# Tensor Engine ordering of the attention score products: each product set split in two, with two new semaphores and a re-ordered PE turn loop

A Trainium2 kernel in raw Bass, reviewed for correctness before it was run.

## The reference

~~~python
import numpy as np
import jax
import jax.numpy as jnp
def _softmax(x, axis=-1):
    return jax.nn.softmax(x, axis=axis)
def _gelu(x):
    return jax.nn.gelu(x, approximate=True)
def _silu(x):
    return jax.nn.silu(x)
def _sigmoid(x):
    return jax.nn.sigmoid(x)
def _layernorm(x, axis=-1, eps=1e-05):
    m = jnp.mean(x, axis=axis, keepdims=True)
    v = jnp.var(x, axis=axis, keepdims=True)
    return (x - m) / jnp.sqrt(v + eps)
def _scatter_add(tgt, idx, src, axis=0):
    return tgt.at[idx].add(src)
def _segment_sum(src, seg, n):
    return jax.ops.segment_sum(src, seg, n)
kernel_name = 'mk_seq_postln_d1_jaxref_r8_f9eae1'
def setup_inputs(seed: int=0):
    np.random.seed(seed)
    _w = jnp.asarray
    def _L0_attn_setup():
        import jax, jax.numpy as jnp
        import numpy as np
        import math
        B, S, HID = (2, 500, 128)
        H, W, STRIDE = (16, 64, 32)
        D = HID // H
        key = jax.random.key(seed)
        ks = jax.random.split(key, 10)
        std = 0.02
        inp = {'hidden_states': jax.random.normal(ks[0], (B, S, HID), dtype=jnp.float32), 'Wq': jax.random.normal(ks[1], (HID, HID), dtype=jnp.float32) * std, 'bq': jnp.zeros((HID,), dtype=jnp.float32), 'Wk': jax.random.normal(ks[2], (HID, HID), dtype=jnp.float32) * std, 'bk': jnp.zeros((HID,), dtype=jnp.float32), 'Wv': jax.random.normal(ks[3], (HID, HID), dtype=jnp.float32) * std, 'bv': jnp.zeros((HID,), dtype=jnp.float32), 'Wo': jax.random.normal(ks[4], (HID, HID), dtype=jnp.float32) * std, 'bo': jnp.zeros((HID,), dtype=jnp.float32), 'pos_bias': jax.random.normal(ks[5], (H, W, W), dtype=jnp.float32) * std}
        return inp
    _L0_attn_in = _L0_attn_setup()
    def _L0_ffn_setup():
        import jax, jax.numpy as jnp
        import numpy as np
        TOP_K = 2
        key = jax.random.key(seed)
        k0, k1, k2, k3, k4 = jax.random.split(key, 5)
        B, S, D, H, E = (4, 256, 128, 256, 8)
        x = jax.random.normal(k0, (B, S, D), dtype=jnp.float32)
        router_w = jax.random.normal(k1, (E, D), dtype=jnp.float32) * D ** (-0.5)
        w_gate = jax.random.normal(k2, (E, D, H), dtype=jnp.float32) * D ** (-0.5)
        w_up = jax.random.normal(k3, (E, D, H), dtype=jnp.float32) * D ** (-0.5)
        w_down = jax.random.normal(k4, (E, H, D), dtype=jnp.float32) * H ** (-0.5)
        return {'x': x, 'router_w': router_w, 'w_gate': w_gate, 'w_up': w_up, 'w_down': w_down}
    _L0_ffn_in = _L0_ffn_setup()
    _d = {'L0_attn_hidden_states': _L0_attn_in['hidden_states'], 'L0_attn_Wq': _L0_attn_in['Wq'], 'L0_attn_bq': _L0_attn_in['bq'], 'L0_attn_Wk': _L0_attn_in['Wk'], 'L0_attn_bk': _L0_attn_in['bk'], 'L0_attn_Wv': _L0_attn_in['Wv'], 'L0_attn_bv': _L0_attn_in['bv'], 'L0_attn_Wo': _L0_attn_in['Wo'], 'L0_attn_bo': _L0_attn_in['bo'], 'L0_attn_pos_bias': _L0_attn_in['pos_bias'], 'L0_ffn_router_w': _L0_ffn_in['router_w'], 'L0_ffn_w_gate': _L0_ffn_in['w_gate'], 'L0_ffn_w_up': _L0_ffn_in['w_up'], 'L0_ffn_w_down': _L0_ffn_in['w_down']}
    _x0 = _d['L0_attn_hidden_states']
    _d['L0_attn_hidden_states'] = jax.random.normal(jax.random.fold_in(jax.random.key(seed), 1), (32, 256, 128), dtype=_x0.dtype)
    del _x0
    return _d
def reference(L0_attn_hidden_states, L0_attn_Wq, L0_attn_bq, L0_attn_Wk, L0_attn_bk, L0_attn_Wv, L0_attn_bv, L0_attn_Wo, L0_attn_bo, L0_attn_pos_bias, L0_ffn_router_w, L0_ffn_w_gate, L0_ffn_w_up, L0_ffn_w_down):
    def _L0_attn_ref(hidden_states, Wq, bq, Wk, bk, Wv, bv, Wo, bo, pos_bias):
        import jax, jax.numpy as jnp
        import numpy as np
        import math
        B, S, HID = (2, 500, 128)
        H, W, STRIDE = (16, 64, 32)
        D = HID // H
        Bb, Ss, Hid = hidden_states.shape
        scale = 1.0 / math.sqrt(D)
        def split_heads(x):
            return x.reshape(Bb, Ss, H, D).transpose(0, 2, 1, 3)
        q = split_heads(hidden_states @ Wq + bq)
        k = split_heads(hidden_states @ Wk + bk)
        v = split_heads(hidden_states @ Wv + bv)
        n_win = (Ss - W) // STRIDE + 1
        starts = jnp.arange(n_win) * STRIDE
        idx = starts[:, None] + jnp.arange(W)
        qw = q[:, :, idx]
        kw = k[:, :, idx]
        vw = v[:, :, idx]
        scores = jnp.einsum('bhnqd,bhnkd->bhnqk', qw, kw) * scale + pos_bias[None, :, None]
        probs = jax.nn.softmax(scores, axis=-1)
        ow = jnp.einsum('bhnqk,bhnkd->bhnqd', probs, vw)
        flat = idx.reshape(-1)
        merged = jnp.zeros((Bb, H, Ss, D), dtype=ow.dtype).at[:, :, flat].add(ow.reshape(Bb, H, -1, D))
        counts = jnp.zeros((Ss,), dtype=jnp.float32).at[flat].add(1.0)
        ls = Ss - W
        qt, kt, vt = (q[:, :, ls:], k[:, :, ls:], v[:, :, ls:])
        st = jnp.einsum('bhqd,bhkd->bhqk', qt, kt) * scale + pos_bias[None]
        ot = jnp.einsum('bhqk,bhkd->bhqd', jax.nn.softmax(st, axis=-1), vt)
        merged = merged.at[:, :, ls:].add(ot)
        counts = counts.at[ls:].add(1.0)
        merged = merged / jnp.clip(counts, 1.0, None)[None, None, :, None]
        ctx = merged.transpose(0, 2, 1, 3).reshape(Bb, Ss, Hid)
        return ctx @ Wo + bo
    def _L0_ffn_ref(x, router_w, w_gate, w_up, w_down):
        import jax, jax.numpy as jnp
        import numpy as np
        TOP_K = 2
        B, S, D = x.shape
        E = router_w.shape[0]
        xt = x.reshape(-1, D)
        logits = xt @ router_w.T
        topk_vals, topk_idx = jax.lax.top_k(logits, TOP_K)
        g = jax.nn.sigmoid(topk_vals)
        g = g / (g.sum(axis=-1, keepdims=True) + 1e-10)
        out = jnp.zeros_like(xt)
        for e in range(E):
            ge = jnp.sum(jnp.where(topk_idx == e, g, jnp.zeros_like(g)), axis=-1)
            h = jax.nn.silu(xt @ w_gate[e]) * (xt @ w_up[e])
            out = out + ge[:, None] * (h @ w_down[e])
        return out.reshape(B, S, D)
    x = L0_attn_hidden_states
    x = _layernorm(x + _L0_attn_ref(x, L0_attn_Wq, L0_attn_bq, L0_attn_Wk, L0_attn_bk, L0_attn_Wv, L0_attn_bv, L0_attn_Wo, L0_attn_bo, L0_attn_pos_bias), axis=-1)
    x = _layernorm(x + _L0_ffn_ref(x, L0_ffn_router_w, L0_ffn_w_gate, L0_ffn_w_up, L0_ffn_w_down), axis=-1)
    return x
_drawn_inputs = setup_inputs
def setup_inputs(seed=0):
    import zlib
    import numpy as np
    out = dict(_drawn_inputs(seed))
    spreads = {'L0_attn_bq': (0.0, 0.8),
     'L0_attn_bk': (0.0, 2.0),
     'L0_attn_bv': (0.0, 0.1),
     'L0_attn_bo': (0.0, 0.1)}
    factors = {'L0_attn_Wq': 7.716, 'L0_attn_Wk': 7.525, 'L0_attn_pos_bias': 26.638}
    for name, (base, spread) in spreads.items():
        noise = np.random.default_rng([zlib.crc32(name.encode()), seed]).standard_normal(out[name].shape)
        drawn = base * np.exp(spread * noise) if base else spread * noise
        out[name] = jnp.asarray(drawn.astype(out[name].dtype))
    for name, factor in factors.items():
        out[name] = (out[name] * factor).astype(out[name].dtype)
    return out
~~~

## The kernel before

This version failed with a data race:

~~~text
PsumBankConflict: PSUM bank conflict (core 0): PE WRITE(score_ps) and the earlier PE WRITE(score_ps) both use PSUM bank 2, partitions 0-31, and nothing orders them: the earlier instruction is PE instruction #29 and engine PE is only synchronized with PE instructions through #6. PSUM collision: two Tensor Engine matmuls from different row tiles (stationary operands at SBUF partitions 0 and 64, tiling mode 32x64) write the same PSUM bank quadrant (partitions 0-63 and 0-63) without ordering. The PE array runs different row tiles of one tiling mode concurrently; on trn2 this is NRT error 1004 (PSUM_COLLISION) at 4 or more fp32 columns per matmul and silently wrong sums at 1-2 columns. Order the two with a semaphore wait, or put them on different banks. (neuron-cc's scheduler fences such pairs, in a pass concourse does not run; Tile serializes the accesses to each PSUM bank.)
Prior Instruction I-1521 :  PE Matmult out=[dt.float32@score_ps_set+192:[[1024, 64], [1, 64]]] in=[dt.float16@stack_set+3584:[[8192, 32], [1, 64]], dt.float16@stack_set+1536:[[8192, 32], [1, 64]]] start_tensor_calc=False stop_tensor_calc=False tile_size=(32, 64) tile_position=(0, 0) 
Current Instruction I-1525 :  PE Matmult out=[dt.float32@score_ps_set+256:[[1024, 64], [1, 64]]] in=[dt.float16@stack_set+526336:[[8192, 32], [1, 64]], dt.float16@stack_set+524288:[[8192, 32], [1, 64]]] start_tensor_calc=False stop_tensor_calc=False tile_size=(32, 64) tile_position=(64, 0) 
~~~

~~~python
from contextlib import ExitStack
import concourse.bass as bass
from concourse import mybir
F32 = mybir.dt.float32
F16 = mybir.dt.float16
BF16 = mybir.dt.bfloat16
U32 = mybir.dt.uint32
ALU = mybir.AluOpType
ACT = mybir.ActivationFunctionType
AX_X = mybir.AxisListType.X
P = 128
B, S, DM = 32, 256, 128
H, W, STRIDE = 16, 64, 32
D = DM // H
E, HID = 8, 256
EPS = 1e-5
SCALE = 1.0 / float(D) ** 0.5
STEPS = B // 2
TOK = 2 * S
TT = TOK // P
G = 4
C = 4
UNITS = [(0, 64), (128, 192), (256, 320), (384, 448), (32, 96), (288, 352), (160, 416)]
NU = len(UNITS)
SHARES = [(1.0, 0.5), (0.5, 0.5), (0.5, 1.0 / 3.0), (2.0 / 3.0, 1.0)]
TURNS = NU + 2
AHEAD = {5: [0], 6: [1, 2], 7: [3, 4], 8: [5, 6]}
def share(first_token):
    w = (first_token % S) // STRIDE
    return 0 if w == 0 else 3 if w == 6 else 2 if w == 5 else 1
def place(j, g):
    return (j % 2) * 8 + (j // 2) * 4 + g
def build(nc, x, wq, bq, wk, bk, wv, bv, wo, bo, bias, bias_t, rw_t, wg, wu, wd, out):
    NT = B * S // P
    x1_dram = nc.dram_tensor("x1_dram", (B * S, DM), F32, kind="Internal").ap()
    scratch = nc.dram_tensor("scratch", (2, 2, 4, C, D * G, TOK), F16, kind="Internal").ap()
    x_steps = x.rearrange("b s d -> (b s) d").rearrange("(i t p) d -> i p t d", t=TT, p=P)
    x1_steps = x1_dram.rearrange("(i t p) d -> i p t d", t=TT, p=P)
    x1_tiles = x1_dram.rearrange("(t p) d -> t p d", p=P)
    out_tiles = out.rearrange("b s d -> (b s) d").rearrange("(t p) d -> t p d", p=P)
    with ExitStack() as ctx:
        def sb(name, shape, dt=F32):
            return ctx.enter_context(nc.sbuf_tensor(name, shape, dt))
        def sem(name):
            return ctx.enter_context(nc.semaphore(name))
        bank = [ctx.enter_context(nc.psum_tensor(f"bank{i}", [P, 512], F32)) for i in range(2)]
        score_ps = ctx.enter_context(nc.psum_tensor("score_ps", [P, 2, 512], F32))
        scoret_ps = ctx.enter_context(nc.psum_tensor("scoret_ps", [P, 2, 512], F32))
        o_ps = ctx.enter_context(nc.psum_tensor("o_ps", [P, 512], F32))
        ctx_ps = ctx.enter_context(nc.psum_tensor("ctx_ps", [P, 512], F32))
        ident = sb("ident", [P, P])
        fold_f = sb("fold_f", [P, P])
        fold = sb("fold", [P, P], F16)
        half = sb("half", [2, P], BF16)
        diag = sb("diag", [P, 4, 64])
        minus_half = sb("minus_half", [P, TT])
        w_q, w_k, w_v, w_o = (sb(n, [P, P]) for n in ("w_q", "w_k", "w_v", "w_o"))
        b_q, b_k, b_v, b_qs = (sb(n, [P, 1]) for n in ("b_q", "b_k", "b_v", "b_qs"))
        b_o = sb("b_o", [P, P])
        bias_f = sb("bias_f", [P, 2, 1024])
        bias_hl = sb("bias_hl", [P, 2, 1024], F16)
        x_sb = sb("x_sb", [P, 2, TT, P])
        xb_sb = sb("xb_sb", [P, 2, TT, P])
        xt_sb = sb("xt_sb", [P, TOK])
        qk_f = sb("qk_f", [P, 2, TOK])
        qk_hl = sb("qk_hl", [P, 2, 2, TOK], F16)
        stack = sb("stack", [P, 2, 2, G, TOK], F16)
        v_sb = sb("v_sb", [P, 2, NU, H, 2, D + 1])
        neg_max = sb("neg_max", [P, 2, NU, H])
        maxt_sb = sb("maxt_sb", [NU * H, P], BF16)
        max_rows = sb("max_rows", [2, 2, NU * H, 64], BF16)
        prob = sb("prob", [P, 2, 1024])
        recip = sb("recip", [P, 8, 2])
        o_sb = sb("o_sb", [P, 2, 2, 8, D])
        ctxt_sb = sb("ctxt_sb", [P, TOK])
        res = sb("res", [P, TT, P])
        stats = sb("stats", [P, TT, 6])
        mean_var = sb("mean_var", [P, TT, 2])
        ve = sb("ve", [P, TT])
        rstd = sb("rstd", [P, TT])
        x1_sb = sb("x1_sb", [P, 2, TT, P])
        consts_in = sem("consts_in")
        bias_in = sem("bias_in")
        made = sem("made")
        constants = sem("constants")
        bqs_ready = sem("bqs_ready")
        dve_made = sem("dve_made")
        x_in = sem("x_in")
        xt_ps = sem("xt_ps")
        xt_ready = sem("xt_ready")
        proj_ps = sem("proj_ps")
        proj_sb = sem("proj_sb")
        halves = sem("halves")
        xb_ready = sem("xb_ready")
        scratched = sem("scratched")
        stacked = sem("stacked")
        s_ready, max_done = sem("s_ready"), sem("max_done")
        maxt_ps, maxt_ready, rows_in = sem("maxt_ps"), sem("maxt_ready"), sem("rows_in")
        st_ready, exp_done, pv_done = sem("st_ready"), sem("exp_done"), sem("pv_done")
        recip_done, norm_done = sem("recip_done"), sem("norm_done")
        ctx_done, ctxt_ready, wo_ps = sem("ctx_done"), sem("ctxt_ready"), sem("wo_ps")
        res_done, stats_done, mv_done = sem("res_done"), sem("stats_done"), sem("mv_done")
        ve_done, rstd_done, x1_done, x1_out = sem("ve_done"), sem("rstd_done"), sem("x1_done"), sem("x1_out")
        N_CONST = 8
        def after(eng, semaphore, count):
            if not isinstance(count, int) or count > 0:
                eng.wait_ge(semaphore, count)
        def settle(eng):
            eng.nop(nofuse=True)
        def all_steps(eng, step):
            step(0, 0, True, False)
            step(1, 1, False, False)
            with eng.Fori(1, STEPS // 2 - 1) as t:
                step(2 * t, 0, False, False)
                step(2 * t + 1, 1, False, False)
            step(STEPS - 2, 0, False, False)
            step(STEPS - 1, 1, False, True)
        with nc.Block() as block:
            @block.sync
            def _(sp):
                for dst, src in ((w_q, wq), (w_k, wk), (w_v, wv), (w_o, wo)):
                    sp.dma_start(dst[:, :], src).then_inc(consts_in, 16)
                for dst, src in ((b_q, bq), (b_k, bk), (b_v, bv)):
                    sp.dma_start(dst[:, :], src.rearrange("(p a) -> p a", a=1)).then_inc(consts_in, 16)
                sp.dma_start(b_o[:, :], bo.rearrange("(a d) -> a d", a=1).to_broadcast([P, DM])).then_inc(consts_in, 16)
                sp.dma_start(x_sb[:, 0, :, :], x_steps[0]).then_inc(x_in, 16)
                for n, src in ((0, bias), (1, bias_t)):
                    for rows in (0, 64):
                        sp.dma_start(bias_f[rows:rows + 64, n, :], src).then_inc(bias_in, 16)
                def stacks(k, par):
                    after(sp, stacked, 32 * k)
                    settle(sp)
                    for n in range(2):
                        sp.wait_ge(halves, 4 * k + 2 * n + 2)
                        for c in range(C):
                            part = c % 2 if n == 0 else c // 2
                            sp.dma_start(scratch[par, n, :, c, :, :], qk_hl[:, n, part, :]).then_inc(scratched, 16)
                    sp.wait_ge(scratched, 16 * 2 * C * (k + 1))
                    for n in range(2):
                        sp.dma_start(stack[:, par, n, :, :],
                                     scratch[par, n].rearrange("j c (d g) t -> (j c d) g t", g=G)).then_inc(stacked, 16)
                def rows(k, par):
                    sp.wait_ge(maxt_ready, k + 1)
                    for a in range(2):
                        sp.dma_start(max_rows[a:a + 1, par, :, :], maxt_sb[:, 64 * a:64 * a + 64]).then_inc(rows_in, 16)
                def store(k, par):
                    sp.wait_ge(x1_done, k + 1)
                    settle(sp)
                    sp.dma_start(x1_steps[k], x1_sb[:, par, :, :]).then_inc(x1_out, 16)
                def step(i, par, first, last):
                    if not last:
                        after(sp, xt_ps, i)
                        after(sp, xb_ready, i)
                        settle(sp)
                        sp.dma_start(x_sb[:, 1 - par, :, :], x_steps[i + 1]).then_inc(x_in, 16)
                    if not first:
                        store(i - 1, 1 - par)
                    if not last:
                        after(sp, st_ready, NU * i)
                        settle(sp)
                        stacks(i + 1, 1 - par)
                        rows(i + 1, 1 - par)
                stacks(0, 0)
                rows(0, 0)
                all_steps(sp, step)
                store(STEPS - 1, 1)
                sp.wait_ge(x1_out, 16 * STEPS)
            @block.gpsimd
            def _(pool):
                count = [0]
                def link(ins):
                    count[0] += 1
                    ins.then_inc(made, 1)
                    pool.wait_ge(made, count[0])
                link(pool.memset(ident[:, :], 0.0))
                link(pool.affine_select(out=ident[:, :], in_=ident[:, :], compare_op=ALU.not_equal, fill=1.0, base=0,
                                        pattern=[[-1, P]], channel_multiplier=1))
                link(pool.memset(fold_f[:, :], 0.0))
                for base in (0, 64, -64):
                    link(pool.affine_select(out=fold_f[:, :], in_=fold_f[:, :], compare_op=ALU.not_equal, fill=1.0,
                                            base=base, pattern=[[-1, P]], channel_multiplier=1))
                link(pool.tensor_copy(fold[:, :], fold_f[:, :]))
                link(pool.memset(half[:, :], 1.0))
                link(pool.affine_select(out=half[:, :], in_=half[:, :], compare_op=ALU.is_ge, fill=0.0, base=0,
                                        pattern=[[1, P]], channel_multiplier=-64))
                link(pool.affine_select(out=half[:, :], in_=half[:, :], compare_op=ALU.is_ge, fill=0.0, base=63,
                                        pattern=[[-1, P]], channel_multiplier=64))
                for n, shares in enumerate(SHARES):
                    for q in range(4):
                        link(pool.tensor_scalar(diag[32 * q:32 * q + 32, n, :], fold_f[32 * q:32 * q + 32, 0:64],
                                                shares[q % 2], None, ALU.mult))
                link(pool.memset(v_sb[:, :, :, :, :, :], 0.0))
                for a in range(2):
                    for par in range(2):
                        link(pool.memset(v_sb[64 * a:64 * a + 64, par, :, :, a, D:D + 1], 1.0))
                pool.memset(minus_half[:, :], -0.5).then_inc(constants, 1)
                def split(k, par):
                    pool.wait_ge(x_in, 16 * (k + 1))
                    after(pool, res_done, k - 1)
                    after(pool, scratched, 16 * 2 * C * k)
                    pool.tensor_tensor(xb_sb[:, par, :, :], x_sb[:, par, :, :],
                                       b_o[:, :].unsqueeze(1).to_broadcast([P, TT, P]), ALU.add).then_inc(xb_ready, 1)
                    for n in range(2):
                        pool.wait_ge(proj_sb, 4 * k + n + 1)
                        settle(pool)
                        pool.tensor_copy(qk_hl[:, n, 0, :], qk_f[:, n, :]).then_inc(halves, 1)
                        pool.wait_ge(halves, 4 * k + 2 * n + 1)
                        pool.tensor_tensor(qk_hl[:, n, 1, :], qk_f[:, n, :], qk_hl[:, n, 0, :], ALU.subtract).then_inc(halves, 1)
                def norm(k, par):
                    pool.wait_ge(mv_done, k + 1)
                    settle(pool)
                    pool.tensor_scalar(ve[:, :], mean_var[:, :, 1], EPS, None, ALU.add).then_inc(ve_done, 1)
                    pool.wait_ge(ve_done, k + 1)
                    pool.tensor_tensor(rstd[:, :], ve[:, :], minus_half[:, :], ALU.pow).then_inc(rstd_done, 1)
                    pool.wait_ge(rstd_done, k + 1)
                    after(pool, x1_out, 16 * k)
                    settle(pool)
                    for t in range(TT):
                        last = pool.tensor_scalar(x1_sb[:, par, t, :], res[:, t, :], mean_var[:, t, 0:1], rstd[:, t:t + 1],
                                                  ALU.subtract, ALU.mult)
                    last.then_inc(x1_done, 1)
                def step(i, par, first, last):
                    if not first:
                        norm(i - 1, 1 - par)
                    if not last:
                        split(i + 1, 1 - par)
                pool.wait_ge(constants, 1)
                pool.wait_ge(consts_in, 16 * N_CONST)
                split(0, 0)
                all_steps(pool, step)
                norm(STEPS - 1, 1)
            @block.scalar
            def _(act):
                act.wait_ge(consts_in, 16 * N_CONST)
                act.mul(b_qs[:, :], b_q[:, :], SCALE).then_inc(bqs_ready, 1)
                act.wait_ge(bqs_ready, 1)
                act.wait_ge(constants, 1)
                def copies(k, par):
                    act.wait_ge(xt_ps, k + 1)
                    after(act, proj_ps, 4 * k)
                    act.copy(xt_sb[:, :], bank[1][:, :]).then_inc(xt_ready, 1)
                    for n, (b, s) in enumerate(((b_qs, SCALE), (b_k, 1.0))):
                        act.wait_ge(proj_ps, 4 * k + n + 1)
                        after(act, halves, 4 * k - 2 + 2 * n)
                        act.activation(qk_f[:, n, :], bank[n][:, :], ACT.Identity, bias=b[:, :], scale=s).then_inc(proj_sb, 1)
                    for n, (u0, u1) in enumerate(((0, 4), (4, NU))):
                        act.wait_ge(proj_ps, 4 * k + n + 3)
                        after(act, pv_done, NU * (k - 1))
                        for a in range(2):
                            rows = slice(64 * a, 64 * a + 64)
                            last = act.copy(v_sb[rows, par, u0:u1, :, a, 0:D],
                                            bank[n][rows, 0:(u1 - u0) * P].rearrange("p (u h d) -> p u h d", h=H, d=D))
                        last.then_inc(proj_sb, 1)
                def ctx_copy(k):
                    act.wait_ge(ctx_done, NU * (k + 1))
                    after(act, wo_ps, k)
                    act.activation(ctxt_sb[:, :], ctx_ps[:, :], ACT.Identity, bias=b_v[:, :], scale=1.0).then_inc(ctxt_ready, 1)
                def step(i, par, first, last):
                    if not first:
                        ctx_copy(i - 1)
                    for u in range(NU):
                        act.wait_ge(st_ready, NU * i + u + 1)
                        after(act, pv_done, NU * i + u - 1)
                        act.activation(prob[:, (par + u) % 2, :], scoret_ps[:, :, :].rearrange("p b c -> p (b c)"),
                                       ACT.Exp).then_inc(exp_done, 1)
                        if u == 1 and not last:
                            copies(i + 1, 1 - par)
                copies(0, 0)
                all_steps(act, step)
                ctx_copy(STEPS - 1)
            @block.vector
            def _(dve):
                dve.wait_ge(bias_in, 64)
                dve.tensor_copy(bias_hl[:, :, :], bias_f[:, :, :]).then_inc(dve_made, 1)
                dve.wait_ge(dve_made, 1)
                dve.tensor_tensor(bias_hl[64:128, :, :], bias_f[64:128, :, :], bias_hl[64:128, :, :],
                                  ALU.subtract).then_inc(dve_made, 1)
                def maximum(k, par, v):
                    dve.wait_ge(s_ready, NU * k + v + 1)
                    dve.tensor_reduce(neg_max[:, par, v, :], score_ps[:, :, :].rearrange("p b (h k) -> p (b h) k", k=W),
                                      AX_X, ALU.max, negate=True).then_inc(max_done, 1)
                def max_copy(k):
                    dve.wait_ge(maxt_ps, k + 1)
                    after(dve, rows_in, 32 * k)
                    dve.tensor_copy(maxt_sb[:, :], bank[0][0:NU * H, 0:P]).then_inc(maxt_ready, 1)
                def normalise(i, par, u):
                    n = NU * i + u
                    dve.wait_ge(pv_done, n + 1)
                    o = o_ps[:, 0:288].rearrange("p (h e a d) -> p h e a d", h=8, e=2, a=2)
                    for e in range(2):
                        rows = slice(64 * e, 64 * e + 64)
                        dve.reciprocal(recip[rows, :, :], o[rows, :, e, :, D]).then_inc(recip_done, 1)
                    dve.wait_ge(recip_done, 2 * n + 2)
                    after(dve, ctx_done, n - 1)
                    for e in range(2):
                        rows = slice(64 * e, 64 * e + 64)
                        last = dve.tensor_tensor(o_sb[rows, (par + u) % 2, :, :, :].rearrange("p a h d -> p h a d"),
                                                 o[rows, :, e, :, 0:D],
                                                 recip[rows, :, :].unsqueeze(3).to_broadcast([64, 8, 2, D]), ALU.mult)
                    last.then_inc(norm_done, 1)
                def residual(k, par):
                    dve.wait_ge(wo_ps, k + 1)
                    dve.wait_ge(xb_ready, k + 1)
                    after(dve, x1_done, k)
                    dve.tensor_tensor(res[:, :, :], bank[0][:, :].rearrange("p (t d) -> p t d", t=TT), xb_sb[:, par, :, :],
                                      ALU.add).then_inc(res_done, 1)
                    dve.wait_ge(res_done, k + 1)
                    for t in range(TT):
                        last = dve.bn_stats(stats[:, t, :], res[:, t, :])
                    last.then_inc(stats_done, 1)
                    dve.wait_ge(stats_done, k + 1)
                    settle(dve)
                    for t in range(TT):
                        last = dve.bn_aggr(mean_var[:, t, :], stats[:, t, :])
                    last.then_inc(mv_done, 1)
                def step(i, par, first, last):
                    if not first:
                        residual(i - 1, 1 - par)
                    for u in range(TURNS):
                        if 1 <= u <= NU:
                            normalise(i, par, u - 1)
                        if not last:
                            for v in AHEAD.get(u, []):
                                maximum(i + 1, 1 - par, v)
                    if not last:
                        max_copy(i + 1)
                for v in range(NU):
                    maximum(0, 0, v)
                max_copy(0)
                all_steps(dve, step)
                residual(STEPS - 1, 1)
            @block.tensor
            def _(pe):
                pe.wait_ge(consts_in, 16 * N_CONST)
                pe.wait_ge(constants, 1)
                def project(k, par):
                    pe.wait_ge(x_in, 16 * (k + 1))
                    after(pe, proj_sb, 4 * k)
                    for t in range(TT):
                        last = pe.transpose(bank[1][:, t * P:(t + 1) * P], x_sb[:, par, t, :], ident[:, :])
                    last.then_inc(xt_ps, 1)
                    after(pe, maxt_ready, k)
                    after(pe, res_done, k - 1)
                    pe.wait_ge(xt_ready, k + 1)
                    pe.matmul(bank[0][:, :], w_q[:, :], xt_sb[:, :], start=True, stop=True).then_inc(proj_ps, 1)
                    pe.matmul(bank[1][:, :], w_k[:, :], xt_sb[:, :], start=True, stop=True).then_inc(proj_ps, 1)
                    for n, (u0, u1) in enumerate(((0, 4), (4, NU))):
                        pe.wait_ge(proj_sb, 4 * k + n + 1)
                        for u in range(u0, u1):
                            a, b = UNITS[u]
                            cols = slice((u - u0) * P, (u - u0 + 1) * P)
                            if b == a + W:
                                last = pe.matmul(bank[n][:, cols], xt_sb[:, a:a + P], w_v[:, :], start=True, stop=True)
                            else:
                                for r, t0 in ((0, a), (W, b)):
                                    last = pe.matmul(bank[n][r:r + W, cols], xt_sb[:, t0:t0 + W], w_v[:, :],
                                                     start=True, stop=True)
                        last.then_inc(proj_ps, 1)
                def products(ps, par, u, a_of, b_of):
                    for jj in range(2):
                        for g in range(G):
                            for a in range(2):
                                t0 = UNITS[u][a]
                                for j in (2 * jj, 2 * jj + 1):
                                    n = place(j, g)
                                    rows = slice(32 * j, 32 * j + 32)
                                    last = pe.matmul(ps[64 * a:64 * a + 64, n // 8, (n % 8) * W:(n % 8 + 1) * W],
                                                     stack[rows, par, a_of, g, t0:t0 + W],
                                                     stack[rows, par, b_of, g, t0:t0 + W],
                                                     start=False, stop=(jj == 1 and g == G - 1), skip_group_check=True)
                    return last
                def scores(k, par, v):
                    if v == 0:
                        pe.wait_ge(stacked, 32 * (k + 1))
                    after(pe, max_done, NU * k + v)
                    for n in range(2):
                        pe.matmul(score_ps[:, n, :], fold[:, :], bias_hl[:, 0, n * 512:n * 512 + 512],
                                  start=True, stop=False, skip_group_check=True)
                    products(score_ps, par, v, 0, 1).then_inc(s_ready, 1)
                def scores_t(i, par, u):
                    if u == 0:
                        pe.wait_ge(rows_in, 32 * (i + 1))
                    after(pe, exp_done, NU * i + u)
                    for n in range(2):
                        pe.matmul(scoret_ps[:, n, :], fold[:, :], bias_hl[:, 1, n * 512:n * 512 + 512],
                                  start=True, stop=False, skip_group_check=True)
                    for n in range(2):
                        pe.matmul(scoret_ps[:, n, :], half[:, :],
                                  max_rows[:, par, u * H + 8 * n:u * H + 8 * n + 8, :].rearrange("a h q -> a (h q)"),
                                  start=False, stop=False, skip_group_check=True)
                    products(scoret_ps, par, u, 1, 0).then_inc(st_ready, 1)
                def values(i, par, u):
                    n = NU * i + u
                    pe.wait_ge(exp_done, n + 1)
                    if u == 0:
                        pe.wait_ge(proj_sb, 4 * (i + 1))
                    after(pe, norm_done, n)
                    for h in range(8):
                        last = pe.matmul(o_ps[:, h * 36:h * 36 + 36], prob[:, (par + u) % 2, h * P:(h + 1) * P],
                                         v_sb[:, par, u, 2 * h:2 * h + 2, :, :].rearrange("p h a d -> p (h a d)"),
                                         start=True, stop=True)
                    last.then_inc(pv_done, 1)
                def context(i, par, u):
                    pe.wait_ge(norm_done, NU * i + u + 1)
                    if u == 0:
                        after(pe, ctxt_ready, i)
                    settle(pe)
                    for a in range(2):
                        t0 = UNITS[u][a]
                        for e in range(2):
                            rows = slice(64 * e, 64 * e + 64)
                            last = pe.matmul(ctx_ps[rows, t0:t0 + W],
                                             o_sb[rows, (par + u) % 2, a, :, :].rearrange("p h d -> p (h d)"),
                                             diag[rows, share(t0), :], start=(u == 0 and a == 0), stop=(u == NU - 1),
                                             skip_group_check=True)
                    last.then_inc(ctx_done, 1)
                def project_out(k):
                    pe.wait_ge(ctxt_ready, k + 1)
                    for t in range(TT):
                        last = pe.matmul(bank[0][:, t * P:(t + 1) * P], ctxt_sb[:, t * P:(t + 1) * P], w_o[:, :],
                                         start=True, stop=True)
                    last.then_inc(wo_ps, 1)
                def turn_maxima(k, par):
                    pe.wait_ge(max_done, NU * (k + 1))
                    pe.wait_ge(proj_sb, 4 * k + 3)
                    pe.transpose(bank[0][0:NU * H, 0:P], neg_max[:, par, :, :].rearrange("p u h -> p (u h)"),
                                 ident[:, :]).then_inc(maxt_ps, 1)
                def step(i, par, first, last):
                    if not first:
                        pe.wait_ge(maxt_ready, i + 1)
                        project_out(i - 1)
                    for u in range(TURNS):
                        if u < NU:
                            scores_t(i, par, u)
                        if 1 <= u <= NU:
                            values(i, par, u - 1)
                        if u >= 2:
                            context(i, par, u - 2)
                        if u == 1 and not last:
                            project(i + 1, 1 - par)
                        if not last:
                            for v in AHEAD.get(u, []):
                                scores(i + 1, 1 - par, v)
                    if not last:
                        turn_maxima(i + 1, 1 - par)
                project(0, 0)
                pe.wait_ge(dve_made, 2)
                for v in range(NU):
                    scores(0, 0, v)
                turn_maxima(0, 0)
                all_steps(pe, step)
                project_out(STEPS - 1)
        if True:
            wgu_sb = sb("wgu_sb", [P, E, 2 * HID])
            wd_sb = sb("wd_sb", [P, E, 2, P])
            rw_sb = sb("rw_sb", [P, E])
            lane = sb("lane", [P, E])
            xin = sb("xin", [P, 2, P])
            xt2 = sb("xt2", [P, P])
            logit = sb("logit", [P, E])
            top = sb("top", [P, E])
            top_at = sb("top_at", [P, E], U32)
            top_f = sb("top_f", [P, 2])
            gate2 = sb("gate2", [P, 2])
            gsum = sb("gsum", [P, 1])
            ginv = sb("ginv", [P, 1])
            gnorm = sb("gnorm", [P, 2])
            pick = sb("pick", [P, 2, E])
            share_e = sb("share_e", [P, E])
            silu_sb = sb("silu_sb", [P, 2, HID])
            h_sb = sb("h_sb", [P, 2, HID])
            ht_sb = sb("ht_sb", [P, 2, HID])
            acc = sb("acc", [P, P])
            stats2 = sb("stats2", [P, 6])
            mv2 = sb("mv2", [P, 2])
            ve2, rstd2 = sb("ve2", [P, 1]), sb("rstd2", [P, 1])
            y_sb = sb("y_sb", [P, 2, P])
            w_in, lane_made = sem("w_in"), sem("lane_made")
            xin_in, xt2_ps, xt2_ready = sem("xin_in"), sem("xt2_ps"), sem("xt2_ready")
            logit_ps, chain, gates = sem("logit_ps"), sem("chain"), sem("gates")
            top_done, shares_done = sem("top_done"), sem("shares_done")
            gu_ps, silu_done, h_done = sem("gu_ps"), sem("silu_done"), sem("h_done")
            ht_ps, ht_ready, y_ps, acc_done = sem("ht_ps"), sem("ht_ready"), sem("y_ps"), sem("acc_done")
            norm2 = sem("norm2")
            mv2_done, ve2_done, rstd2_done, y_done, y_out = (sem(n) for n in ("mv2_done", "ve2_done", "rstd2_done", "y_done", "y_out"))
            def all_tiles(eng, tile):
                tile(0, 0)
                tile(1, 1)
                with eng.Fori(1, NT // 2 - 1) as t:
                    tile(2 * t, 0)
                    tile(2 * t + 1, 1)
                tile(NT - 2, 0)
                tile(NT - 1, 1)
            with nc.Block() as block:
                @block.sync
                def _(sp):
                    sp.dma_start(xin[:, 0, :], x1_tiles[0]).then_inc(xin_in, 16)
                    sp.dma_start(rw_sb[:, :], rw_t).then_inc(w_in, 16)
                    sp.dma_start(wgu_sb[:, :, 0:HID], wg.rearrange("e d h -> d e h")).then_inc(w_in, 16)
                    sp.dma_start(wgu_sb[:, :, HID:2 * HID], wu.rearrange("e d h -> d e h")).then_inc(w_in, 16)
                    sp.dma_start(wd_sb[:, :, :, :], wd.rearrange("e (n p) d -> p e n d", p=P)).then_inc(w_in, 16)
                    def tile(n, par):
                        if not (isinstance(n, int) and n == NT - 1):
                            after(sp, acc_done, E * n)
                            settle(sp)
                            sp.dma_start(xin[:, 1 - par, :], x1_tiles[n + 1]).then_inc(xin_in, 16)
                        sp.wait_ge(y_done, n + 1)
                        settle(sp)
                        sp.dma_start(out_tiles[n], y_sb[:, par, :]).then_inc(y_out, 16)
                    all_tiles(sp, tile)
                    sp.wait_ge(y_out, 16 * NT)
                @block.gpsimd
                def _(pool):
                    pool.iota(lane[:, :], pattern=[[1, E]], base=0, channel_multiplier=0,
                              allow_small_or_imprecise_dtypes=True).then_inc(lane_made, 1)
                    def tile(n, par):
                        pool.wait_ge(mv2_done, n + 1)
                        after(pool, y_done, n)
                        settle(pool)
                        pool.tensor_scalar(ve2[:, :], mv2[:, 1:2], EPS, None, ALU.add).then_inc(ve2_done, 1)
                        pool.wait_ge(ve2_done, n + 1)
                        pool.tensor_tensor(rstd2[:, :], ve2[:, :], minus_half[:, 0:1], ALU.pow).then_inc(rstd2_done, 1)
                    all_tiles(pool, tile)
                @block.scalar
                def _(act):
                    def tile(n, par):
                        act.wait_ge(xt2_ps, n + 1)
                        after(act, gu_ps, E * n)
                        act.copy(xt2[:, :], bank[0][:, 0:P]).then_inc(xt2_ready, 1)
                        act.wait_ge(top_done, n + 1)
                        after(act, shares_done, n)
                        act.activation(gate2[:, :], top[:, 0:2], ACT.Sigmoid).then_inc(gates, 1)
                        for e in range(E):
                            m = E * n + e
                            act.wait_ge(gu_ps, m + 1)
                            after(act, h_done, m - 1)
                            act.activation(silu_sb[:, e % 2, :], score_ps[:, e % 2, 0:HID], ACT.Silu).then_inc(silu_done, 1)
                            if e:
                                turn(m - 1, (e - 1) % 2)
                        turn(E * n + E - 1, (E - 1) % 2)
                    def turn(m, b):
                        act.wait_ge(ht_ps, m + 1)
                        after(act, y_ps, m - 1)
                        act.copy(ht_sb[:, b, :], scoret_ps[:, b, 0:HID]).then_inc(ht_ready, 1)
                    all_tiles(act, tile)
                @block.vector
                def _(dve):
                    dve.wait_ge(lane_made, 1)
                    CH = 7
                    def tile(n, par):
                        dve.wait_ge(logit_ps, n + 1)
                        step = [CH * n]
                        def link(ins):
                            step[0] = step[0] + 1
                            ins.then_inc(chain, 1)
                            dve.wait_ge(chain, step[0])
                            settle(dve)
                        after(dve, gates, n)
                        link(dve.tensor_copy(logit[:, :], bank[1][:, 0:E]))
                        link(dve.max(top[:, :], logit[:, :]))
                        dve.max_index(top_at[:, :], top[:, :], logit[:, :]).then_inc(top_done, 1)
                        dve.wait_ge(top_done, n + 1)
                        link(dve.tensor_copy(top_f[:, :], top_at[:, 0:2]))
                        dve.wait_ge(gates, n + 1)
                        link(dve.tensor_scalar(gsum[:, :], gate2[:, 0:1], gate2[:, 1:2], 1e-10, ALU.add, ALU.add))
                        link(dve.reciprocal(ginv[:, :], gsum[:, :]))
                        link(dve.tensor_scalar(gnorm[:, :], gate2[:, :], ginv[:, 0:1], None, ALU.mult))
                        for c in range(2):
                            last = dve.tensor_scalar(pick[:, c, :], lane[:, :], top_f[:, c:c + 1], gnorm[:, c:c + 1],
                                                     ALU.is_equal, ALU.mult)
                        link(last)
                        dve.tensor_tensor(share_e[:, :], pick[:, 0, :], pick[:, 1, :], ALU.add).then_inc(shares_done, 1)
                        dve.wait_ge(shares_done, n + 1)
                        for e in range(E):
                            m = E * n + e
                            dve.wait_ge(silu_done, m + 1)
                            after(dve, ht_ps, m - 1)
                            dve.tensor_tensor(h_sb[:, e % 2, :], silu_sb[:, e % 2, :], score_ps[:, e % 2, HID:2 * HID],
                                              ALU.mult).then_inc(h_done, 1)
                            if e:
                                add(n, par, e - 1)
                        add(n, par, E - 1)
                        dve.bn_stats(stats2[:, :], acc[:, :]).then_inc(norm2, 1)
                        dve.wait_ge(norm2, n + 1)
                        settle(dve)
                        dve.bn_aggr(mv2[:, :], stats2[:, :]).then_inc(mv2_done, 1)
                        dve.wait_ge(rstd2_done, n + 1)
                        after(dve, y_out, 16 * n)
                        dve.tensor_scalar(y_sb[:, par, :], acc[:, :], mv2[:, 0:1], rstd2[:, 0:1], ALU.subtract,
                                          ALU.mult).then_inc(y_done, 1)
                        dve.engine_nop() if False else None
                        dve.wait_ge(y_done, n + 1)
                    def add(n, par, e):
                        m = E * n + e
                        dve.wait_ge(y_ps, m + 1)
                        after(dve, acc_done, m)
                        y = (o_ps, ctx_ps)[e % 2]
                        dve.scalar_tensor_tensor(out=acc[:, :], in0=y[:, 0:P], scalar=share_e[:, e:e + 1],
                                                 in1=acc[:, :] if e else xin[:, par, :], op0=ALU.mult,
                                                 op1=ALU.add).then_inc(acc_done, 1)
                        if e == E - 1:
                            dve.wait_ge(acc_done, m + 1)
                    all_tiles(dve, tile)
                @block.tensor
                def _(pe):
                    pe.wait_ge(w_in, 64)
                    def tile(n, par):
                        pe.wait_ge(xin_in, 16 * (n + 1))
                        pe.transpose(bank[0][:, 0:P], xin[:, par, :], ident[:, :]).then_inc(xt2_ps, 1)
                        pe.wait_ge(xt2_ready, n + 1)
                        after(pe, top_done, n)
                        pe.matmul(bank[1][:, 0:E], xt2[:, :], rw_sb[:, :], start=True, stop=True).then_inc(logit_ps, 1)
                        for e in range(E):
                            m = E * n + e
                            after(pe, h_done, m - 1)
                            pe.matmul(score_ps[:, e % 2, :], xt2[:, :], wgu_sb[:, e, :], start=True, stop=True).then_inc(gu_ps, 1)
                            if e:
                                turn(m - 1, (e - 1) % 2)
                            if e > 1:
                                down(m - 2, e - 2)
                        turn(E * n + E - 1, (E - 1) % 2)
                        down(E * n + E - 2, E - 2)
                        down(E * n + E - 1, E - 1)
                    def turn(m, b):
                        pe.wait_ge(h_done, m + 1)
                        after(pe, ht_ready, m - 1)
                        for c in range(2):
                            last = pe.transpose(scoret_ps[:, b, c * P:(c + 1) * P], h_sb[:, b, c * P:(c + 1) * P], ident[:, :])
                        last.then_inc(ht_ps, 1)
                    def down(m, e):
                        pe.wait_ge(ht_ready, m + 1)
                        after(pe, acc_done, m - 1)
                        y = (o_ps, ctx_ps)[e % 2]
                        for c in range(2):
                            last = pe.matmul(y[:, 0:P], ht_sb[:, e % 2, c * P:(c + 1) * P], wd_sb[:, e, c, :],
                                             start=(c == 0), stop=(c == 1))
                        last.then_inc(y_ps, 1)
                    all_tiles(pe, tile)
def kernel(**inputs):
    import numpy as np
    import concourse.bacc as bacc
    from concourse import mybir as mb
    from concourse.bass_utils import run_bass_kernel_spmd
    a = {n.replace("L0_attn_", "").replace("L0_ffn_", ""): np.asarray(v) for n, v in inputs.items()}
    qk = np.array([8 * (4 * g + j) + d for j in range(4) for d in range(D) for g in range(G)])
    order = np.empty(H, int)
    for j in range(4):
        for g in range(G):
            order[place(j, g)] = 4 * g + j
    vals = np.array([8 * h + d for h in order for d in range(D)])
    turned = np.array([8 * h + d for h in np.concatenate([order[0::2], order[1::2]]) for d in range(D)])
    bias = a["pos_bias"][order]
    arrays = {
        "x": a["hidden_states"], "wq": a["Wq"][:, qk], "bq": a["bq"][qk], "wk": a["Wk"][:, qk], "bk": a["bk"][qk],
        "wv": a["Wv"][:, vals], "bv": a["bv"][turned], "wo": a["Wo"][turned], "bo": a["bo"],
        "bias": bias.transpose(1, 0, 2).reshape(W, H * W), "bias_t": bias.transpose(2, 0, 1).reshape(W, H * W),
        "rw_t": a["router_w"].T, "wg": a["w_gate"], "wu": a["w_up"], "wd": a["w_down"],
    }
    nc = bacc.Bacc("TRN2", target_bir_lowering=False, num_devices=1)
    feeds, args = {}, []
    for name, v in arrays.items():
        v = np.ascontiguousarray(v)
        feeds[f"in_{name}"] = v
        args.append(nc.dram_tensor(f"in_{name}", v.shape, mb.dt.from_np(v.dtype), kind="ExternalInput").ap())
    args.append(nc.dram_tensor("out_0", (B, S, DM), mb.dt.float32, kind="ExternalOutput").ap())
    build(nc, *args)
    r = run_bass_kernel_spmd(nc, [feeds], core_ids=[0])
    return r.results[0]["out_0"]
~~~

## The change

Each score tile sums four 32-row tiles of the stacked fp16 halves into two PSUM banks, with row tiles 0 and 64 sharing one bank and 32 and 96 the other. The change issues rows 0/32 as a first half and rows 64/96 as a second half. A semaphore raised by the last matmul of the first half is awaited before the second half starts, so no two row tiles meet unordered in one bank. Other work (the other score tile, the values, the context) is placed between the halves to hide the wait.

~~~diff
--- before.py
+++ after.py
@@ -93,8 +93,9 @@
         halves = sem("halves")
         xb_ready = sem("xb_ready")
         scratched = sem("scratched")
         stacked = sem("stacked")
+        s_half, st_half = sem("s_half"), sem("st_half")
         s_ready, max_done = sem("s_ready"), sem("max_done")
         maxt_ps, maxt_ready, rows_in = sem("maxt_ps"), sem("maxt_ready"), sem("rows_in")
         st_ready, exp_done, pv_done = sem("st_ready"), sem("exp_done"), sem("pv_done")
         recip_done, norm_done = sem("recip_done"), sem("norm_done")
@@ -355,30 +356,32 @@
                                 for r, t0 in ((0, a), (W, b)):
                                     last = pe.matmul(bank[n][r:r + W, cols], xt_sb[:, t0:t0 + W], w_v[:, :],
                                                      start=True, stop=True)
                         last.then_inc(proj_ps, 1)
-                def products(ps, par, u, a_of, b_of):
-                    for jj in range(2):
-                        for g in range(G):
-                            for a in range(2):
-                                t0 = UNITS[u][a]
-                                for j in (2 * jj, 2 * jj + 1):
-                                    n = place(j, g)
-                                    rows = slice(32 * j, 32 * j + 32)
-                                    last = pe.matmul(ps[64 * a:64 * a + 64, n // 8, (n % 8) * W:(n % 8 + 1) * W],
-                                                     stack[rows, par, a_of, g, t0:t0 + W],
-                                                     stack[rows, par, b_of, g, t0:t0 + W],
-                                                     start=False, stop=(jj == 1 and g == G - 1), skip_group_check=True)
+                def products(ps, par, u, a_of, b_of, jj):
+                    for g in range(G):
+                        for a in range(2):
+                            t0 = UNITS[u][a]
+                            for j in (2 * jj, 2 * jj + 1):
+                                n = place(j, g)
+                                rows = slice(32 * j, 32 * j + 32)
+                                last = pe.matmul(ps[64 * a:64 * a + 64, n // 8, (n % 8) * W:(n % 8 + 1) * W],
+                                                 stack[rows, par, a_of, g, t0:t0 + W],
+                                                 stack[rows, par, b_of, g, t0:t0 + W],
+                                                 start=False, stop=(jj == 1 and g == G - 1), skip_group_check=True)
                     return last
-                def scores(k, par, v):
+                def scores_a(k, par, v):
                     if v == 0:
                         pe.wait_ge(stacked, 32 * (k + 1))
                     after(pe, max_done, NU * k + v)
                     for n in range(2):
                         pe.matmul(score_ps[:, n, :], fold[:, :], bias_hl[:, 0, n * 512:n * 512 + 512],
                                   start=True, stop=False, skip_group_check=True)
-                    products(score_ps, par, v, 0, 1).then_inc(s_ready, 1)
-                def scores_t(i, par, u):
+                    products(score_ps, par, v, 0, 1, 0).then_inc(s_half, 1)
+                def scores_b(k, par, v):
+                    pe.wait_ge(s_half, NU * k + v + 1)
+                    products(score_ps, par, v, 0, 1, 1).then_inc(s_ready, 1)
+                def scores_t_a(i, par, u):
                     if u == 0:
                         pe.wait_ge(rows_in, 32 * (i + 1))
                     after(pe, exp_done, NU * i + u)
                     for n in range(2):
@@ -387,9 +390,12 @@
                     for n in range(2):
                         pe.matmul(scoret_ps[:, n, :], half[:, :],
                                   max_rows[:, par, u * H + 8 * n:u * H + 8 * n + 8, :].rearrange("a h q -> a (h q)"),
                                   start=False, stop=False, skip_group_check=True)
-                    products(scoret_ps, par, u, 1, 0).then_inc(st_ready, 1)
+                    products(scoret_ps, par, u, 1, 0, 0).then_inc(st_half, 1)
+                def scores_t_b(i, par, u):
+                    pe.wait_ge(st_half, NU * i + u + 1)
+                    products(scoret_ps, par, u, 1, 0, 1).then_inc(st_ready, 1)
                 def values(i, par, u):
                     n = NU * i + u
                     pe.wait_ge(exp_done, n + 1)
                     if u == 0:
@@ -429,25 +435,34 @@
                     if not first:
                         pe.wait_ge(maxt_ready, i + 1)
                         project_out(i - 1)
                     for u in range(TURNS):
+                        ahead = [] if last else AHEAD.get(u, [])
                         if u < NU:
-                            scores_t(i, par, u)
+                            scores_t_a(i, par, u)
+                        if ahead:
+                            scores_a(i + 1, 1 - par, ahead[0])
                         if 1 <= u <= NU:
                             values(i, par, u - 1)
+                        if u < NU:
+                            scores_t_b(i, par, u)
+                        if ahead:
+                            scores_b(i + 1, 1 - par, ahead[0])
+                        if len(ahead) > 1:
+                            scores_a(i + 1, 1 - par, ahead[1])
                         if u >= 2:
                             context(i, par, u - 2)
+                        if len(ahead) > 1:
+                            scores_b(i + 1, 1 - par, ahead[1])
                         if u == 1 and not last:
                             project(i + 1, 1 - par)
-                        if not last:
-                            for v in AHEAD.get(u, []):
-                                scores(i + 1, 1 - par, v)
                     if not last:
                         turn_maxima(i + 1, 1 - par)
                 project(0, 0)
                 pe.wait_ge(dve_made, 2)
                 for v in range(NU):
-                    scores(0, 0, v)
+                    scores_a(0, 0, v)
+                    scores_b(0, 0, v)
                 turn_maxima(0, 0)
                 all_steps(pe, step)
                 project_out(STEPS - 1)
         if True:
~~~

## The check

The check is the build for the chip, then a run in the instruction-level simulator with its race detector on. The run must end, and the outputs must be finite and agree with the reference within bounds. The ways it can end:

A. it passes
B. a data race: two accesses to the same memory (SBUF, PSUM or DRAM) that nothing orders, a PSUM bank conflict among them
C. a semaphore race: a wait that different increments can meet, or an increment or clear that is not ordered with a wait and can change what the wait sees
D. deadlock or hang: instructions wait on each other for ever, whether the build finds the cycle, the simulator stops, or the run times out
E. NaN or inf turns up in an output or on the way
F. wrong values: finite, but they differ from the reference by more than the check allows
G. a read of memory that was never written or still holds another tile's data, or an access out of bounds
H. the build refuses the kernel: no space, an operand or instruction that the hardware rules do not allow, or a check of the builder such as low-precision accumulation
I. the chip stops the program with an error

## The review, before the run

**The reported conflict.** `place(j, g)` gives bank `j % 2`. Row tiles 0 and 64 share bank 2 of `score_ps`, and 32 and 96 share bank 3. PE #29 (j=0, g=3) met #33 (j=2, g=0) while PE was synchronized only through #6. Now `.then_inc(s_half, 1)` sits on the last jj=0 matmul (#32), and `scores_b` opens with `pe.wait_ge(s_half, NU * k + v + 1)`. PE is then synchronized through #32, which covers #29 to #31. Inside one half, each bank sees a single row tile; a=0 and a=1 are column tiles on separate partitions. Safe.

**Reuse of the score banks.** `scores_a` waits `max_done` at NU*k+v. The DVE reduction behind it waited for `s_ready` on the last jj=1 matmul. `scores_t_a` waits `exp_done` in the same way. Safe.

**Counts.** There is one `s_half` increment per (k, v) and one `st_half` per (i, u). The waits are 7k+v+1 and 7i+u+1, and halves always run a then b. Only PE raises them, and no later increment can precede the wait. The prologue gives `s_half` 1 to 7, and step 0 continues at 8.

**Deadlock in the new turn order.**
- Turn 5: `scores_a(0)` needs `stacked` before `values(4)`. SP needs `halves`, the projection copies of turn 1 and the store of step i-1; none waits for turn 5.
- Turn 6: `scores_a(1)` needs maximum 0, which follows `normalise(4)`, fed by `values(4)` of turn 5. `scores_a(2)` needs maximum 1, behind `normalise(5)`. That needs `values(5)`, already issued, and `ctx_done` 7i+4, reached by context 3 in turn 5.
- Turn 7: maximum 3 sits behind `normalise(6)`, which needs `values(6)`, now earlier in the turn, and context 4 from turn 6.
- Turn 8: no normalise remains, and context 6 needs only `norm_done` 7i+7.
- `exp(u)` needs `scores_t_b(u)` and `values(u-2)`, both issued in time. No cycle.

**Other row tiles.** `context` uses 64x64 tiles with row tile 0 on partitions 0-63 and 64 on 64-127, so quadrants are disjoint. The rest of the PE work is K=128, apart from `half` (K=2).

**`half` into the products.** The `half` matmul writes both `scoret_ps` banks from row 0 with 128 columns. The j=1 product then writes the second bank from row 32 with no wait between. The tiling modes should differ (32x128 against 32x64), and the message concerns tiles of one mode. The previous run also let the unsynchronized `fold` (#16) precede the j=1 product in bank 3 without complaint.

**Buffers in flight.**
- `stack` and `max_rows`: SP waits `st_ready` 7i before refilling.
- `scratch`: `stacked` 32k, then all eight `scratched` DMAs.
- `prob`: parity follows 7i+u; `pv_done` n-1 guards it.
- `o_sb`: `ctx_done` n-1.
- `bank[0]`: `maxt_ready`, `res_done` and `proj_sb` cover every change of owner. The last `project_out` is ordered through `norm_done`, because DVE waited for its own `res_done` first.

**Accumulation.** `fold` with start=True sets all bits in both banks before the products add. In `ctx_ps`, both row halves start at u=0, a=0, and units 0-3 cover all 512 columns.

**Values.** Four (hi, lo) combinations give the full q·k product. `SHARES` matches the doubled tail window. The bf16 maximum cancels in the softmax. Head order agrees between `place`, `vals`, `turned` and the bias. `v_sb` is zeroed with ones columns, so there is no unwritten read.

**Second block.** `chain` has seven links per tile, matching CH = 7. `xin_in` is weaker: the DMA for tile n+1 starts after `acc_done` 8n, which does not prove that the DMA for tile n has landed. Both feed the same semaphore, and the Trainium skill's DMA page warns against two in-flight DMAs sharing one. In practice they are a whole tile apart, and this change does not touch the block.

Least trust: the first run of `scores_t_a`, where `half` hands its banks to the products, followed by `xin_in`.

Chances: A 76, B 8, C 6, D 3, E 1, F 3, G 1, H 1, I 1.

Forecast: A.

## The result

The version failed with a semaphore race.

~~~text
SemaphoreRace: SP (I-5585) increments semaphore 139:xin_in from 32 to 48 and is not ordered after PE (I-6749)'s wait for it >= 32, which can be met by SP (I-5579) (incremented it to 32) and also by this update: on hardware the wait may pass after either.
~~~

## The repair

A later version passed the same check. Against the failing version:

~~~diff
--- before.py
+++ after.py
@@ -491,7 +491,8 @@
             ve2, rstd2 = sb("ve2", [P, 1]), sb("rstd2", [P, 1])
             y_sb = sb("y_sb", [P, 2, P])
             w_in, lane_made = sem("w_in"), sem("lane_made")
-            xin_in, xt2_ps, xt2_ready = sem("xin_in"), sem("xt2_ps"), sem("xt2_ready")
+            xin_in = [sem("xin_in0"), sem("xin_in1")]
+            xt2_ps, xt2_ready = sem("xt2_ps"), sem("xt2_ready")
             logit_ps, chain, gates = sem("logit_ps"), sem("chain"), sem("gates")
             top_done, shares_done = sem("top_done"), sem("shares_done")
             gu_ps, silu_done, h_done = sem("gu_ps"), sem("silu_done"), sem("h_done")
@@ -499,26 +500,26 @@
             norm2 = sem("norm2")
             mv2_done, ve2_done, rstd2_done, y_done, y_out = (sem(n) for n in ("mv2_done", "ve2_done", "rstd2_done", "y_done", "y_out"))
             def all_tiles(eng, tile):
-                tile(0, 0)
-                tile(1, 1)
+                tile(0, 0, 0)
+                tile(1, 1, 0)
                 with eng.Fori(1, NT // 2 - 1) as t:
-                    tile(2 * t, 0)
-                    tile(2 * t + 1, 1)
-                tile(NT - 2, 0)
-                tile(NT - 1, 1)
+                    tile(2 * t, 0, t)
+                    tile(2 * t + 1, 1, t)
+                tile(NT - 2, 0, NT // 2 - 1)
+                tile(NT - 1, 1, NT // 2 - 1)
             with nc.Block() as block:
                 @block.sync
                 def _(sp):
-                    sp.dma_start(xin[:, 0, :], x1_tiles[0]).then_inc(xin_in, 16)
+                    sp.dma_start(xin[:, 0, :], x1_tiles[0]).then_inc(xin_in[0], 16)
                     sp.dma_start(rw_sb[:, :], rw_t).then_inc(w_in, 16)
                     sp.dma_start(wgu_sb[:, :, 0:HID], wg.rearrange("e d h -> d e h")).then_inc(w_in, 16)
                     sp.dma_start(wgu_sb[:, :, HID:2 * HID], wu.rearrange("e d h -> d e h")).then_inc(w_in, 16)
                     sp.dma_start(wd_sb[:, :, :, :], wd.rearrange("e (n p) d -> p e n d", p=P)).then_inc(w_in, 16)
-                    def tile(n, par):
+                    def tile(n, par, t):
                         if not (isinstance(n, int) and n == NT - 1):
                             after(sp, acc_done, E * n)
                             settle(sp)
-                            sp.dma_start(xin[:, 1 - par, :], x1_tiles[n + 1]).then_inc(xin_in, 16)
+                            sp.dma_start(xin[:, 1 - par, :], x1_tiles[n + 1]).then_inc(xin_in[1 - par], 16)
                         sp.wait_ge(y_done, n + 1)
                         settle(sp)
                         sp.dma_start(out_tiles[n], y_sb[:, par, :]).then_inc(y_out, 16)
@@ -528,7 +529,7 @@
                 def _(pool):
                     pool.iota(lane[:, :], pattern=[[1, E]], base=0, channel_multiplier=0,
                               allow_small_or_imprecise_dtypes=True).then_inc(lane_made, 1)
-                    def tile(n, par):
+                    def tile(n, par, t):
                         pool.wait_ge(mv2_done, n + 1)
                         after(pool, y_done, n)
                         settle(pool)
@@ -538,7 +539,7 @@
                     all_tiles(pool, tile)
                 @block.scalar
                 def _(act):
-                    def tile(n, par):
+                    def tile(n, par, t):
                         act.wait_ge(xt2_ps, n + 1)
                         after(act, gu_ps, E * n)
                         act.copy(xt2[:, :], bank[0][:, 0:P]).then_inc(xt2_ready, 1)
@@ -562,7 +563,7 @@
                 def _(dve):
                     dve.wait_ge(lane_made, 1)
                     CH = 7
-                    def tile(n, par):
+                    def tile(n, par, t):
                         dve.wait_ge(logit_ps, n + 1)
                         step = [CH * n]
                         def link(ins):
@@ -619,8 +620,8 @@
                 @block.tensor
                 def _(pe):
                     pe.wait_ge(w_in, 64)
-                    def tile(n, par):
-                        pe.wait_ge(xin_in, 16 * (n + 1))
+                    def tile(n, par, t):
+                        pe.wait_ge(xin_in[par], 16 * (t + 1))
                         pe.transpose(bank[0][:, 0:P], xin[:, par, :], ident[:, :]).then_inc(xt2_ps, 1)
                         pe.wait_ge(xt2_ready, n + 1)
                         after(pe, top_done, n)
~~~

## Why

**The fault.** It lies in the second block, in lines the change did not edit. Both slots of `xin` report to one semaphore. SP loads ahead with `sp.dma_start(xin[:, 1 - par, :], x1_tiles[n + 1]).then_inc(xin_in, 16)`. PE takes a tile with `pe.wait_ge(xin_in, 16 * (n + 1))`.

**The numbers.**
- SP's preamble load of tile 0 raises `xin_in` from 0 to 16.
- `tile(0, 0)` on SP has no wait in front of its load, because `after(sp, acc_done, E * n)` with n = 0 emits nothing. Loading tile 1 raises the count from 16 to 32. By this count that is I-5579.
- `tile(1, 1)` on SP loads tile 2 and raises it from 32 to 48. That is I-5585.
- PE's wait for 32 is 16 * (1 + 1), in its `tile(1, 1)`. That is I-6749.

**What precedes the increment to 48.** SP has waited for `y_done` 1 and `acc_done` 8. Both come from tile 0: `acc_done` 8 is DVE's `add(0, par, 7)`, which waited for `y_ps` 8, raised by PE's last `down` of tile 0. PE's wait for tile 1 follows that `down` in PE's program order. Nothing leads from that wait back to SP before I-5585.

So tile 2's load may be issued before PE has passed its wait, and while tile 1's load may still be in flight. A count of 32 then need not mean that tile 1 has landed. The same holds for later n: tile n+1's load follows the end of tile n-1, not PE's wait for tile n.

**Relation to the change.** The earlier version stopped at the PSUM conflict in the first block. This run stopped at a semaphore of the second block. The repair leaves `s_half`, `st_half` and the new turn order alone, and the repaired version passes. The split of the products therefore holds; the old race came into view once the earlier failure was gone.

**The repair.** Three pieces remove the fault together.
- `xin_in = [sem("xin_in0"), sem("xin_in1")]` gives each slot its own semaphore.
- SP raises `xin_in[1 - par]`, and the preamble raises `xin_in[0]`.
- PE waits with `pe.wait_ge(xin_in[par], 16 * (t + 1))`, where t counts the uses of that slot.

On `xin_in[0]`, tile 0 makes 16 and tile 2 makes 32. Tile 2's load still waits for `acc_done` 8, which needs PE's whole tile 0, including its wait for 16. On `xin_in[1]`, tile 3's load waits for `acc_done` 16, which needs PE's tile 1. On these two semaphores, each increment after the first now follows the previous wait on the same semaphore. The last two tiles of NT = 64 have t = 31 and wait for 512 on their own semaphore.

This is a cure: the count now stands for one slot's loads only. The extra argument `t` in `all_tiles` and in the SP, Pool, ACT and DVE versions of `tile` is plumbing; those engines do not use it. Splitting `xt2_ps, xt2_ready` onto its own line changes nothing.

A smaller repair, not run, would keep one semaphore and make SP wait for `xt2_ps` at n + 1 before it loads tile n+1. That wait follows PE's `xin_in` wait for tile n, but it starts the prefetch later.

**Not settled.** SP waits for nothing between the loads that raise `xin_in` to 16 and to 32, yet the tool did not name PE's wait for 16. Why the tool named the next pair is not shown. The repair removes both pairs.

## On a chip

It could do harm: the Trainium skill's DMA page says that with two DMAs in flight on one semaphore, early engine completions of the later one can fill the count before the earlier has landed, and that stale reads were seen on trn2. Here PE could transpose, and DVE's `add` could read, stale bytes of `xin`. For the reported pair, tile 1's load would have to be still unfinished after all eight experts of tile 0, so by the code the window is narrow; no chip run is shown.

## The review in hindsight

The review found the mechanism but forecast A and gave C 6. It wrote that the load for tile n+1 starts "after `acc_done` 8n, which does not prove that the DMA for tile n has landed", that both loads feed one semaphore, and that the DMA page warns against this.

The step that went wrong is the next one: "In practice they are a whole tile apart, and this change does not touch the block." Distance in time was taken for order, and the edge of the diff for the edge of the check. A race detector asks for a chain of waits, and the previous failure had come in the first block, so it said nothing about the second.

A comparison in the code would have decided it. In the first block `x_in` is also shared by two slots, but SP passes `rows(i, par)`, which waits for `maxt_ready` i + 1, before it loads step i + 1. That wait lies behind PE's `project(i)` and its `x_in` wait. SP's `tile` in the second block has only `acc_done` and `y_done` of tile n-1 there, and no such link.

The review's trace of the new halves, their counts and the turn order was right: the repaired version passes with those lines unchanged.

## What to carry to other kernels

For each semaphore that prefetch DMAs raise, name the wait on the issuing engine that proves the consumer has already passed its wait for the previous load, or that the loads which that wait counts have landed. If none exists, one remedy is to give each buffer slot its own semaphore and count that slot's uses; then ask the same question of each slot's semaphore, because a slot's next load must still follow the consumer's wait for, and last read of, the previous one. When an earlier version stopped at an early failure, read the parts after it as if they had never run, whether or not the change touches them; a long gap in time does not replace a chain of waits.
